# A change to a kernel

A Trainium2 kernel in raw Bass. Each change is traced through the code before it is run; then its result is given, and at the end why.

## The inputs

From the reference program:

~~~python
kernel_name = 'mk_gnn_resnorm_d4_gnn_r32_b15f36'
~~~

The reference program's inputs, by name, type and shape:

~~~text
x: float32 [3125, 128]
src: int32 [100000]
dst: int32 [100000]
edge_attr_3: float32 [100000, 3]
edge_attr_4: float32 [100000, 4]
edge_attr_8: float32 [100000, 8]
node_type_4: int32 [3125]
L0_gnn_eps: float32 []
L0_gnn_W1: float32 [128, 128]
L0_gnn_b1: float32 [128]
L0_gnn_W2: float32 [128, 128]
L0_gnn_b2: float32 [128]
L0_gnn_gamma: float32 [128]
L0_gnn_beta: float32 [128]
L1_gnn_W_up_s: float32 [32, 32]
L1_gnn_W_up_v: float32 [32, 32]
L1_gnn_W_r1: float32 [8, 8]
L1_gnn_W_r2: float32 [8, 128]
L1_gnn_W_dn_s: float32 [64, 64]
L1_gnn_W_dn_v: float32 [64, 32]
L1_gnn_W_sk_s: float32 [4, 32, 64]
L1_gnn_W_sk_v: float32 [4, 32, 32]
L2_gnn_Wq: float32 [128, 128]
L2_gnn_bq: float32 [128]
L2_gnn_Wk: float32 [128, 128]
L2_gnn_bk: float32 [128]
L2_gnn_Wv: float32 [128, 128]
L2_gnn_bv: float32 [128]
L2_gnn_gamma: float32 [128]
L2_gnn_beta: float32 [128]
L3_gnn_W1: float32 [128, 128]
L3_gnn_as1: float32 [128]
L3_gnn_ad1: float32 [128]
L3_gnn_We1: float32 [3, 128]
L3_gnn_ae1: float32 [128]
L3_gnn_b1: float32 [128]
L3_gnn_g1: float32 [128]
L3_gnn_be1: float32 [128]
L3_gnn_W2: float32 [128, 128]
L3_gnn_as2: float32 [128]
L3_gnn_ad2: float32 [128]
L3_gnn_We2: float32 [3, 128]
L3_gnn_ae2: float32 [128]
L3_gnn_b2: float32 [128]
L3_gnn_g2: float32 [128]
L3_gnn_be2: float32 [128]
L3_gnn_W3: float32 [128, 128]
L3_gnn_as3: float32 [128]
L3_gnn_ad3: float32 [128]
L3_gnn_We3: float32 [3, 128]
L3_gnn_ae3: float32 [128]
L3_gnn_b3: float32 [128]
L3_gnn_g3: float32 [128]
L3_gnn_be3: float32 [128]
~~~

## The kernel

This version passes the check below. Parts that the changes do not touch are left out, as marked.

~~~python
from contextlib import ExitStack
from itertools import count as numbers
import concourse.bass as bass
from concourse import mybir
F32 = mybir.dt.float32
I32 = mybir.dt.int32
ALU = mybir.AluOpType
ACT = mybir.ActivationFunctionType
AX = mybir.AxisListType
NODES = 3125
EDGES = 100000
D = 128
LANES = 125
BLOCKS = NODES // LANES
PER_LANE = EDGES // LANES
SLOTS = 128
GROUP = 4
PAIR = 2
GROUP_PAIRS = GROUP // PAIR
MOST_PAIRS = (EDGES + BLOCKS * (PAIR * SLOTS - 1)) // (PAIR * SLOTS)
GROUPS = -(-MOST_PAIRS // GROUP_PAIRS)
PAIRS = GROUPS * GROUP_PAIRS
TILES = PAIRS * PAIR
RECORD = 16
CHUNK = 8
# ... lines 26 to 29 left out
RADIAL = 8
FAR = -1e30
# ... lines 32 to 41 left out
RING = 4
DEEP = 8
CREDIT = DEEP
REGISTERS = numbers()
def made(k):
    return k + (CREDIT + 1)
def free(k, ring=RING):
    return k + (CREDIT + 1 - ring)
# ... lines 50 to 58 left out
def in_steps(engine, count, stages, ring=RING):
    lead = -(-max(max(lag for lag, _ in stages), ring) // ring) * ring
    def step(n):
        for lag, stage in stages:
            if 0 <= n - lag < count:
                stage(n - lag, (n - lag) % ring, (n - lag) // ring)
    for n in range(lead):
        step(n)
    first, last = CREDIT + 1 - ring - max(lag for lag, _ in stages), CREDIT + ring
    names = {c: engine.alloc_register(f"count{next(REGISTERS)}") for c in range(max(first, CREDIT + 1 - lead), last + 1)}
    with engine.Fori(lead // ring, count // ring) as i:
        for c, register in names.items():
            engine.reg_mov(register, i * ring + c)
        for turn in range(ring):
            for lag, stage in stages:
                q = turn - lag
                stage(Turn(i, ring, q, names), q % ring, i + q // ring)
    for register in names.values():
        engine.free_register(register)
    for n in range(count // ring * ring, count + lead):
        step(n)
# ... lines 80 to 90 left out
    def sbuf(self, name, shape, dtype=F32):
        return self.stack.enter_context(self.nc.sbuf_tensor(f"{self.name}_{name}", shape, dtype))
# ... lines 93 to 102 left out
def row_of(vector, partitions):
    return vector.rearrange("(a n) -> a n", a=1).to_broadcast([partitions, vector.shape[0]])
def constants(nc, m):
    with Phase(nc, "constants") as ph:
        step, whole = ph.sem("step"), ph.sem("whole")
        ramp = ph.sbuf("ramp", [128, PAIRS], I32)
# ... lines 109 to 111 left out
        def _(pool):
            chain = Chain(pool, step)
            chain(pool.memset(m.ones[:, :], 1.0))
            chain(pool.memset(m.ident[:, :], 0.0))
            chain(pool.affine_select(out=m.ident[:, :], in_=m.ident[:, :], compare_op=ALU.not_equal, fill=1.0,
# ... lines 117 to 119 left out
            chain(pool.iota(ramp[:, :], pattern=[[1, PAIRS]], base=0, channel_multiplier=0))
            chain(pool.tensor_copy(m.ramp[:, :], ramp[:, :]))
# ... lines 122 to 127 left out
def put_in_order(nc, m, name, key, row, place, pair_block, runs=False):
    with Phase(nc, name) as ph:
# ... lines 130 to 153 left out
        def _(dve):
            chain = Chain(dve, step)
            chain(dve.tensor_scalar(first_node[:, :], m.ramp[0:LANES, 0:BLOCKS], float(LANES), None, ALU.mult))
# ... lines 157 to 186 left out
            with dve.Fori(0, BLOCKS) as b:
                dve.wait_ge(step, b * 3 + before)
                dve.tensor_scalar(inside[:, :], blk[:, :], m.ramp[0:LANES, ds(b, 1)], None, ALU.is_equal)\
# ... lines 190 to 195 left out
                dve.copy_predicated(out=position[:, :], mask=inside[:, :].bitcast(I32), data=count[:, :])\
# ... lines 197 to 205 left out
            with dve.Fori(0, BLOCKS - 1) as b:
                dve.wait_ge(step, b + before)
                dve.scalar_tensor_tensor(pair_blk[:, :], m.ramp[:, 0:PAIRS], pair_end[:, ds(b, 1)], pair_blk[:, :],
# ... lines 209 to 228 left out
def scatter_records(nc, m, name, table, width, row, parts, clear):
    steps = PER_LANE // CHUNK
    with Phase(nc, name) as ph:
# ... lines 232 to 235 left out
        index = ph.sbuf("index", [LANES, 2, CHUNK], I32)
# ... lines 237 to 239 left out
        def _(dve):
            dve.memset(clear[:, :], 0.0).then_inc(cleared, 1)
            def fill(k, s, used):
# ... lines 243 to 245 left out
                for first, n, source in mine["dve"]:
                    last = dve.tensor_copy(record[:, s, :, first:first + n], source[:, ds(k * CHUNK, CHUNK), :])
                last.then_inc(by_dve, 1)
            in_steps(dve, steps, [(0, fill)], 2)
        @block.scalar
        def _(act):
            def fill(k, s, used):
# ... lines 253 to 255 left out
                act.copy(index[:, s, :], row[:, ds(k * CHUNK, CHUNK)])
                for first, n, source in mine["act"]:
                    last = act.copy(record[:, s, :, first:first + n], source[:, ds(k * CHUNK, CHUNK), :])
                last.then_inc(by_act, 1)
            in_steps(act, steps, [(0, fill)], 2)
        @block.gpsimd
        def _(pool):
            pool.wait_ge(zeros_out, 16)
            def scatter(k, s, used):
# ... lines 265 to 268 left out
                for c in range(CHUNK):
                    pool.indirect_dma_start(
                        out=table[:, :], out_offset=bass.IndirectOffsetOnAxis(ap=index[:, s, c:c + 1], axis=0),
                        in_=record[:, s, c, :], in_offset=None).then_inc(scattered[s], 16)
            in_steps(pool, steps, [(0, scatter)], 2)
# ... lines 274 to 282 left out
def one_hots(dve, m, onehot, place):
    return dve.tensor_tensor(
        onehot, m.ramp[:, 1:1 + LANES].unsqueeze(1).to_broadcast([SLOTS, GROUP, LANES]),
        place.to_broadcast([SLOTS, GROUP, LANES]), ALU.is_equal)
def gathers(pool, table, rows, index, gathered):
    for j in range(GROUP):
        pool.indirect_dma_start(out=rows[:, j, :], out_offset=None, in_=table,
                                in_offset=bass.IndirectOffsetOnAxis(ap=index[:, j:j + 1], axis=0))\
            .then_inc(gathered, 16)
def index_stage(act, m, index, source, gathered, ready):
    def stage(k, s, used):
        if not is_new(used):
            act.wait_ge(gathered[s], used * (16 * GROUP))
            act.nop(nofuse=True)
        act.copy(index[:, s, :], source[:, ds(k * GROUP, GROUP)]).then_inc(ready, 1)
    return stage
def gather_stage(pool, table, rows, index, gathered, index_ready, rows_used, ring=RING):
    def stage(k, s, used):
        pool.wait_ge(index_ready, made(k))
# ... lines 302 to 304 left out
        gathers(pool, table, rows[:, s], index[:, s], gathered[s])
# ... lines 306 to 312 left out
def add_stage(dve, m, blocks, width, sums_of_pair, summed, first_added, added):
    def stage(k, s, used):
        for p in range(GROUP_PAIRS):
            b = dve.value_load(blocks[0:1, ds(k * GROUP_PAIRS + p, 1)], min_val=0, max_val=BLOCKS - 1)
# ... lines 317 to 319 left out
            dve.wait_ge(*((added, free(k, 1)) if p == 0 else (first_added, made(k))))
            dve.tensor_tensor(m.acc[:, ds(b, 1), 0:width], m.acc[:, ds(b, 1), 0:width], sums_of_pair(s % 2, p),
                              ALU.add).then_inc(first_added if p == 0 else added, 1)
    return stage
def sum_pairs(pe, left, right, sums_of_pair, s):
    for j in range(GROUP):
        last = pe.matmul(sums_of_pair(s % 2, j // PAIR), left(j), right(j), start=j % PAIR == 0,
                         stop=j % PAIR == PAIR - 1)
    return last
def sum_neighbours(nc, m, table):
    with Phase(nc, "gin") as ph:
        gathered = software_dma_sems(nc, m, ph, RING)
        index_ready, onehot_ready, summed, first_added, added, cleared = (
            ph.sem(x) for x in ("index_ready", "onehot_ready", "summed", "first_added", "added", "cleared"))
        index = ph.sbuf("index", [SLOTS, RING, GROUP], I32)
        rows = ph.sbuf("rows", [SLOTS, RING, GROUP, D])
        onehot = ph.sbuf("onehot", [SLOTS, RING, GROUP, LANES])
        sums = ph.psum("sums", [128, 2, 512])
        block = ph.block()
        def sums_of_pair(s, p):
            return sums[0:LANES, s, p * D:(p + 1) * D]
        @block.scalar
        def _(act):
            act.sem_inc(index_ready, CREDIT)
            in_steps(act, GROUPS, [(0, index_stage(act, m, index, m.sender, gathered, index_ready))])
        @block.gpsimd
        def _(pool):
            in_steps(pool, GROUPS, [(0, gather_stage(pool, table, rows, index, gathered, index_ready, summed))])
        @block.tensor
        def _(pe):
            pe.sem_inc(summed, CREDIT)
            def sum_tiles(k, s, used):
                pe.wait_ge(gathered[s], used * (16 * GROUP) + 16 * GROUP)
                pe.wait_ge(onehot_ready, made(k))
                pe.wait_ge(added, free(k, 2))
                sum_pairs(pe, lambda j: onehot[:, s, j, :], lambda j: rows[:, s, j, :], sums_of_pair, s)\
                    .then_inc(summed, 1)
            in_steps(pe, GROUPS, [(0, sum_tiles)])
        @block.vector
        def _(dve):
            dve.memset(m.acc[:, :, 0:D], 0.0).then_inc(cleared, 1)
            dve.wait_ge(cleared, 1)
            for s in (onehot_ready, first_added, added):
                dve.sem_inc(s, CREDIT)
            in_steps(dve, GROUPS, [
                (0, match_stage(dve, m, onehot, m.record, onehot_ready, summed)),
                (1, add_stage(dve, m, m.receiver_block, D, sums_of_pair, summed, first_added, added)),
            ])
def per_node(vector):
    return vector.unsqueeze(2).to_broadcast([LANES, BLOCKS, D])
def per_column(row):
    return row.unsqueeze(1).to_broadcast([LANES, BLOCKS, D])
# ... lines 372 to 397 left out
def gin_nodes(nc, m, x, eps, w1, b1, w2, b2, gamma, beta):
    with Phase(nc, "gin_nodes") as ph:
# ... lines 400 to 422 left out
        def _(dve):
# ... lines 424 to 440 left out
            in_steps(dve, BLOCKS, [(0, copy_z), (1, add_out)], 2)
# ... lines 442 to 448 left out
        def _(pe):
# ... lines 450 to 452 left out
            def turn(b, s, used):
                pe.wait_ge(z_copied, made(b))
                pe.wait_ge(zt_ready, free(b, 2))
                pe.transpose(turned[:, s, 0:LANES], z[:, s, :], m.ident[0:LANES, 0:LANES]).then_inc(z_turned, 1)
# ... lines 457 to 464 left out
            in_steps(pe, BLOCKS, [(0, turn), (0, first), (0, second)], 2)
        @block.scalar
        def _(act):
# ... lines 468 to 478 left out
            in_steps(act, BLOCKS, [(0, copy_zt), (0, relu)], 2)
            norms.roots(act)
def projections(ph, name, src, weights, width, out_banks, evacuate, evacuator):
# ... lines 482 to 489 left out
    def dve(e, m):
# ... lines 491 to 502 left out
        in_steps(e, BLOCKS, [(0, copy)] + [(1, take)] * (evacuator == "dve"), 2)
        if evacuator == "dve":
            e.wait_ge(taken, made(BLOCKS - 1))
    def act(e, m):
# ... lines 507 to 517 left out
        in_steps(e, BLOCKS, [(0, copy_xt)] + [(1, take)] * (evacuator == "act"), 2)
    def pe(e, m):
        e.sem_inc(turned_done, CREDIT)
        e.sem_inc(multiplied, CREDIT)
        def turn(b, s, used):
            e.wait_ge(copied, made(b))
            e.wait_ge(xt_ready, free(b, 2))
            for c in range(chunks):
                last = e.transpose(turned[:, s, c * LANES:(c + 1) * LANES], x[:, s, c, :], m.ident[0:LANES, 0:LANES])
            last.then_inc(turned_done, 1)
        def multiply(b, s, used):
            e.wait_ge(xt_ready, made(b))
            e.wait_ge(taken, free(b, out_banks))
            for piece in range(pieces):
                low, high = 512 * piece, min(512 * piece + 512, width)
                for c in range(chunks):
                    last = e.matmul(outs[0:LANES, s % out_banks, piece, 0:high - low], xt[:, s, c, :],
                                    weights[c][:, low:high], start=c == 0, stop=c == chunks - 1)
            last.then_inc(multiplied, 1)
        in_steps(e, BLOCKS, [(0, turn), (0, multiply)], 2)
# ... lines 538 to 582 left out
def equivariant_sources(nc, m, table):
    with Phase(nc, "equivariant_sources") as ph:
# ... lines 585 to 589 left out
        def evacuate(b, s, outs):
            e = holder["dve"]
            e.tensor_scalar(up[:, ds(b, 1), :], outs[:, 0, 0:D], MUL ** -0.5, None, ALU.mult)
            for z in range(SPECIES):
# ... lines 594 to 596 left out
                for first, end, at in pieces:
                    values = outs[:, at // 512, at % 512:at % 512 + end - first]
                    target = m.skip[:, ds(b, 1), first:end]
                    if z == 0:
                        last = e.tensor_scalar(target, values, m.is_species[:, ds(b, 1), z], None, ALU.mult)
                    else:
                        last = e.scalar_tensor_tensor(target, values, m.is_species[:, ds(b, 1), z], target, ALU.mult,
                                                      ALU.add)
                if z < SPECIES - 1:
                    last.then_inc(part, 1)
                    e.wait_ge(part, b * (SPECIES - 1) + (z + 1))
                    e.nop(nofuse=True)
            return last
# ... lines 610 to 627 left out
def equivariant_messages(nc, m, table):
    with Phase(nc, "equivariant") as ph:
        gathered = software_dma_sems(nc, m, ph, RING)
        (index_ready, onehot_ready, record_ready, record_turned, turned_ready, hidden_summed, hidden_ready,
         weights_made, products, parts, messages_ready, summed, added, cleared) = (
            ph.sem(x) for x in ("index_ready", "onehot_ready", "record_ready", "record_turned", "turned_ready",
                                "hidden_summed", "hidden_ready", "weights_made", "products", "parts",
                                "messages_ready", "summed", "added", "cleared"))
        first_added = ph.sem("first_added")
        index = ph.sbuf("index", [SLOTS, RING, GROUP], I32)
        rows = ph.sbuf("rows", [SLOTS, RING, GROUP, D])
        onehot = ph.sbuf("onehot", [SLOTS, RING, GROUP, LANES])
        record = ph.sbuf("record", [SLOTS, RING, GROUP, RECORD])
# ... lines 641 to 649 left out
        sums = ph.psum("sums", [128, 2, GROUP_PAIRS, 2 * D])
        block = ph.block()
        def sums_of_pair(s, p):
            return sums[0:LANES, s, p, :]
        @block.scalar
        def _(act):
            for s in (index_ready, record_ready, turned_ready, hidden_ready):
# ... lines 657 to 665 left out
            def silu(k, s, used):
                act.wait_ge(hidden_summed, made(k))
                act.wait_ge(weights_made, free(k, 2))
                act.activation(hidden[:, s % 2, :], hidden_sum[0:GROUP * RADIAL, 0, 0:SLOTS], ACT.Silu,
                               scale=RADIAL ** -0.5).then_inc(hidden_ready, 1)
            in_steps(act, GROUPS, [(0, index_stage(act, m, index, m.sender, gathered, index_ready)),
                                   (1, copy_record), (1, copy_turned), (1, silu)])
        @block.gpsimd
        def _(pool):
            in_steps(pool, GROUPS, [(0, gather_stage(pool, table, rows, index, gathered, index_ready, products))])
        @block.tensor
        def _(pe):
            for s in (record_turned, hidden_summed, weights_made, summed):
                pe.sem_inc(s, CREDIT)
            def turn_record(k, s, used):
# ... lines 681 to 683 left out
                pe.transpose(radial[0:GROUP * RECORD, 0, 0:SLOTS], record[:, s, :, :].rearrange("p j w -> p (j w)"),
                             m.ident[:, :]).then_inc(record_turned, 1)
# ... lines 686 to 696 left out
            def sum_tiles(k, s, used):
                pe.wait_ge(messages_ready, made(k))
                pe.wait_ge(onehot_ready, made(k))
                pe.wait_ge(added, free(k, 2))
                sum_pairs(pe, lambda j: onehot[:, s, j, :], lambda j: message[:, s % 2, j, :], sums_of_pair, s)\
                    .then_inc(summed, 1)
            in_steps(pe, GROUPS, [(1, turn_record), (1, hide), (1, make_weights), (3, sum_tiles)])
        @block.vector
        def _(dve):
            dve.memset(m.acc[:, :, :], 0.0).then_inc(cleared, 1)
            dve.wait_ge(cleared, 1)
            for s in (onehot_ready, products, messages_ready, first_added, added):
                dve.sem_inc(s, CREDIT)
            def messages(k, s, used):
# ... lines 711 to 713 left out
                y = record[:, s, :, 5:8].unsqueeze(3).to_broadcast([SLOTS, GROUP, 3, MUL])
                w_ss, w_vs, w_vt, w_st = (weight[:, p, :, MUL * n:MUL * (n + 1)] for n in range(4))
                halves = message[:, p, :, 2 * MUL:].rearrange("p j (i h k) -> p j i h k", i=3, h=2)
                dve.wait_ge(gathered[s], used * (16 * GROUP) + 16 * GROUP)
# ... lines 718 to 733 left out
                dve.tensor_tensor(halves[:, :, :, 1, :], scalar_vt[:, p, :, :].unsqueeze(2).to_broadcast(
                    [SLOTS, GROUP, 3, MUL]), y, ALU.mult)
                dve.tensor_tensor(halves[:, :, :, 0, :], vectors, w_vs.unsqueeze(2).to_broadcast(
# ... lines 737 to 741 left out
            in_steps(dve, GROUPS, [
                (2, match_stage(dve, m, onehot, m.record, onehot_ready, summed)),
                (3, messages),
                (4, add_stage(dve, m, m.receiver_block, 2 * D, sums_of_pair, summed, first_added, added)),
# ... lines 746 to 785 left out
def attention_weights(nc, m, wq, bq, wk, bk, wv, bv):
    with Phase(nc, "attention_weights") as ph:
# ... lines 788 to 797 left out
        def _(pe):
            pe.wait_ge(loaded, 96)
            for n in range(3):
                last = pe.transpose(bank[:, n * D:(n + 1) * D], raw[:, n, :], m.ident[:, :])
            last.then_inc(turned, 1)
# ... lines 803 to 834 left out
def attention_messages(nc, m, table):
    wide = D + HEADS
    with Phase(nc, "attention") as ph:
        gathered = software_dma_sems(nc, m, ph, RING)
        (index_ready, onehot_ready, onehot_turned, turned_ready, queries_ready, parts, scores_ready, exp_ready,
         messages_ready, summed, added, cleared) = (
            ph.sem(x) for x in ("index_ready", "onehot_ready", "onehot_turned", "turned_ready", "queries_ready",
                                "parts", "scores_ready", "exp_ready", "messages_ready", "summed", "added", "cleared"))
        index = ph.sbuf("index", [SLOTS, RING, GROUP], I32)
        rows = ph.sbuf("rows", [SLOTS, RING, GROUP, 2 * D])
        onehot = ph.sbuf("onehot", [SLOTS, RING, GROUP, LANES])
        turned = ph.sbuf("turned", [LANES, RING, GROUP, SLOTS])
        product = ph.sbuf("product", [SLOTS, 2, GROUP, D])
        score = ph.sbuf("score", [SLOTS, 2, GROUP, HEADS])
        message = ph.sbuf("message", [SLOTS, RING, GROUP, wide])
        turned_bank = ph.psum("turned_bank", [128, GROUP, SLOTS])
        query_bank = ph.psum("query_bank", [128, 2, GROUP, D])
        sums = ph.psum("sums", [128, 2, 512])
        first_added = ph.sem("first_added")
        block = ph.block()
        def sums_of_pair(s, p):
            return sums[0:LANES, s, p * wide:(p + 1) * wide]
        @block.scalar
        def _(act):
            for s in (index_ready, turned_ready, exp_ready):
                act.sem_inc(s, CREDIT)
            def copy_turned(k, s, used):
                act.wait_ge(onehot_turned, made(k))
                act.wait_ge(queries_ready, free(k))
                act.copy(turned[:, s, :, :], turned_bank[0:LANES, :, :]).then_inc(turned_ready, 1)
            def exponentials(k, s, used):
# ... lines 866 to 868 left out
            in_steps(act, GROUPS, [(0, index_stage(act, m, index, m.receiver, gathered, index_ready)),
                                   (1, copy_turned), (2, exponentials)])
        @block.gpsimd
        def _(pool):
            in_steps(pool, GROUPS, [(0, gather_stage(pool, table, rows, index, gathered, index_ready,
                                                     messages_ready))])
        @block.tensor
        def _(pe):
            for s in (onehot_turned, queries_ready, summed):
                pe.sem_inc(s, CREDIT)
            def turn(k, s, used):
                pe.wait_ge(onehot_ready, made(k))
                pe.wait_ge(turned_ready, free(k, 1))
                for j in range(GROUP):
                    last = pe.transpose(turned_bank[0:LANES, j, :], onehot[:, s, j, :], m.ident[:, :])
                last.then_inc(onehot_turned, 1)
            def queries(k, s, used):
                for j in range(GROUP):
                    if j % PAIR == 0:
                        b = pe.value_load(m.sender_block[0:1, ds(k * GROUP_PAIRS + j // PAIR, 1)], min_val=0,
# ... lines 889 to 894 left out
                    last = pe.matmul(query_bank[:, s % 2, j, :], turned[:, s, j, :], m.query[:, ds(b, 1), :],
                                     start=True, stop=True)
                last.then_inc(queries_ready, 1)
            def sum_tiles(k, s, used):
                pe.wait_ge(messages_ready, made(k))
                pe.wait_ge(added, free(k, 2))
                sum_pairs(pe, lambda j: onehot[:, s, j, :], lambda j: message[:, s, j, :], sums_of_pair, s)\
                    .then_inc(summed, 1)
            in_steps(pe, GROUPS, [(1, turn), (1, queries), (3, sum_tiles)])
        @block.vector
        def _(dve):
            dve.memset(m.acc[:, :, 0:wide], 0.0).then_inc(cleared, 1)
            dve.wait_ge(cleared, 1)
            for s in (onehot_ready, scores_ready, messages_ready, first_added, added):
                dve.sem_inc(s, CREDIT)
            def scores(k, s, used):
                p = s % 2
                dve.wait_ge(gathered[s], used * (16 * GROUP) + 16 * GROUP)
# ... lines 913 to 928 left out
            def messages(k, s, used):
                dve.wait_ge(exp_ready, made(k))
                dve.nop(nofuse=True)
                dve.tensor_tensor(message[:, s, :, 0:D].rearrange("p j (h c) -> p j h c", h=HEADS),
                                  rows[:, s, :, D:2 * D].rearrange("p j (h c) -> p j h c", h=HEADS),
                                  message[:, s, :, D:wide].unsqueeze(3).to_broadcast([SLOTS, GROUP, HEADS, HEAD]),
                                  ALU.mult).then_inc(messages_ready, 1)
            in_steps(dve, GROUPS, [
                (1, match_stage(dve, m, onehot, m.sender_place, onehot_ready, summed)),
                (2, scores), (3, messages),
                (4, add_stage(dve, m, m.sender_block, wide, sums_of_pair, summed, first_added, added)),
            ])
def attention_nodes(nc, m, gamma, beta):
    with Phase(nc, "attention_nodes") as ph:
# ... lines 943 to 952 left out
        def _(dve):
# ... lines 954 to 957 left out
            for h in range(HEADS):
                at = slice(h * HEAD, (h + 1) * HEAD)
                chain(dve.tensor_tensor(r[:, :, at], m.acc[:, :, at],
                                        m.acc[:, :, D + h:D + h + 1].to_broadcast([LANES, BLOCKS, HEAD]), ALU.mult))
# ... lines 962 to 971 left out
WIDE = D + 2
def edge_logits(nc, m, layers):
    with Phase(nc, "edge_logits") as ph:
# ... lines 975 to 990 left out
        def _(dve):
# ... lines 992 to 995 left out
            for n in range(3):
                chain(dve.tensor_scalar(diagonal[:, n, :], m.ident[0:3, 0:3], factor[:, n:n + 1], None, ALU.mult))
# ... lines 998 to 1009 left out
            chain(dve.tensor_scalar(empty[:, :], m.record[:, :, 1], 0.0, FAR, ALU.is_equal, ALU.mult))
# ... lines 1011 to 1017 left out
            pe.matmul(bank[:, 0, 0:9], m.ones[0:3, :], diagonal[:, :, :].rearrange("p n a -> p (n a)"), start=True,
                      stop=True).then_inc(spread, 1)
            pe.wait_ge(asked, 2)
            pe.matmul(bank[0:LANES, 1, 0:3], m.ones[:, 0:LANES], total[:, :], start=True, stop=True)\
                .then_inc(spread, 1)
def gat_sources(nc, m, source, w, a_src, a_dst, table):
    with Phase(nc, f"gat{m.layer}_sources") as ph:
        stored, loaded, step, h_done = ph.sem("stored"), ph.sem("loaded"), ph.sem("step"), ph.sem("h_done")
        w_t = ph.sbuf("w", [D, D])
        a_src_t, a_dst_t = ph.sbuf("a_src", [LANES, D]), ph.sbuf("a_dst", [LANES, D])
        product = ph.sbuf("product", [LANES, BLOCKS, D])
        by_block = ph.sbuf("by_block", [BLOCKS, LANES])
        bank = ph.psum("bank", [128, 2, 512])
        al_d_ready, turned, copied, al_d_spread = (
            ph.sem(x) for x in ("al_d_ready", "turned", "copied", "al_d_spread"))
        block = ph.block()
        holder = {}
        def evacuate(b, s, outs):
            return holder["dve"].tensor_copy(m.h[:, ds(b, 1), 0:D], outs[:, 0, 0:D])
        dve_steps, act_steps, pe_steps = projections(ph, "h", source, [w_t], D, 2, evacuate, "dve")
        @block.vector
        def _(dve):
            holder["dve"] = dve
            chain = Chain(dve, step)
            dve_steps(dve, m)
            dve.wait_ge(loaded, 48)
            chain(dve.memset(m.h[:, :, D:D + 1], 1.0))
            chain(dve.memset(m.node_terms[:, 0:1, :], FAR))
            for a, target, done in ((a_src_t, m.h[:, :, D + 1], h_done), (a_dst_t, m.al_d[:, :], al_d_ready)):
                chain(dve.tensor_tensor(product[:, :, :], m.h[:, :, 0:D], per_column(a[:, :]), ALU.mult))
                chain(dve.tensor_reduce(target, product[:, :, :], AX.X, ALU.add))
                dve.sem_inc(done, 1)
            dve.wait_ge(turned, 1)
            chain(dve.tensor_copy(by_block[:, :], bank[0:BLOCKS, 0, 0:LANES]))
            dve.sem_inc(copied, 1)
            dve.wait_ge(al_d_spread, 1)
            chain(dve.tensor_copy(m.node_terms[:, 1:1 + PAIRS, 1], bank[0:LANES, 1, 0:PAIRS]))
        @block.scalar
        def _(act):
            act_steps(act, m)
        @block.tensor
        def _(pe):
            pe.wait_ge(loaded, 48)
            pe_steps(pe, m)
            pe.wait_ge(al_d_ready, 1)
            pe.transpose(bank[0:BLOCKS, 0, 0:LANES], m.al_d[:, :], m.ident[0:LANES, 0:LANES]).then_inc(turned, 1)
            pe.wait_ge(copied, 1)
            pe.matmul(bank[0:LANES, 1, 0:PAIRS], by_block[:, :], m.pair_is[:, :], start=True, stop=True)\
                .then_inc(al_d_spread, 1)
        @block.sync
        def _(sp):
            sp.dma_start(w_t[:, :], w).then_inc(loaded, 16)
            sp.dma_start(a_src_t[:, :], row_of(a_src, LANES)).then_inc(loaded, 16)
            sp.dma_start(a_dst_t[:, :], row_of(a_dst, LANES)).then_inc(loaded, 16)
            sp.wait_ge(h_done, 1)
            sp.dma_start(table.rearrange("(b p) f -> p b f", p=LANES), m.h[:, :, :]).then_inc(stored, 16)
            sp.wait_ge(stored, 16)
def gat_messages(nc, m, table):
    with Phase(nc, f"gat{m.layer}") as ph:
        gathered = software_dma_sems(nc, m, ph, DEEP)
        (index_ready, other_ready, other_turned, turned_ready, source_ready, masked_ready, masked_turned, found,
         with_al_d, found_alpha, top_ready, first_drop, drop_ready, scale_ready, terms_spread, edge_sum, edge_alpha,
         shift_ready, exp_ready, weighted_ready, summed, first_added, added, stored, cleared, tops_out) = (
            ph.sem(x) for x in (
                "index_ready", "other_ready", "other_turned", "turned_ready", "source_ready", "masked_ready",
                "masked_turned", "found", "with_al_d", "found_alpha", "top_ready", "first_drop", "drop_ready",
                "scale_ready", "terms_spread", "edge_sum", "edge_alpha", "shift_ready", "exp_ready",
# ... lines 1085 to 1091 stand in the diff
        source = ph.sbuf("source", [SLOTS, RING, GROUP])
        alpha = ph.sbuf("alpha", [SLOTS, 2, GROUP])
        weight = ph.sbuf("weight", [SLOTS, 2, GROUP])
        top = ph.sbuf("top", [LANES, 2, GROUP_PAIRS])
        drop = ph.sbuf("drop", [LANES, 2, GROUP_PAIRS])
        scale = ph.sbuf("scale", [LANES, RING, GROUP_PAIRS])
        run = ph.sbuf("run", [LANES, RING, GROUP_PAIRS, D + 1])
        turned_bank = ph.psum("turned_bank", [128, GROUP, SLOTS])
        masked_bank = ph.psum("masked_bank", [128, GROUP, SLOTS])
        terms_bank = ph.psum("terms_bank", [128, 2, 512])
        sums = ph.psum("sums", [128, 2, 512])
        block = ph.block()
        def sums_of_pair(s, p):
            return sums[0:LANES, s, p * (D + 1):(p + 1) * (D + 1)]
        def spread(s):
            return terms_bank[:, s, 0:2 * GROUP].rearrange("p (j t) -> p j t", t=2)
        @block.scalar
        def _(act):
            for s in (index_ready, turned_ready, scale_ready, exp_ready, stored):
                act.sem_inc(s, CREDIT)
            def turn_over(k, s, used):
                s = s % RING
                act.wait_ge(other_turned, made(k))
                act.wait_ge(terms_spread, free(k))
                act.activation(turned[:, s, :, :], turned_bank[0:LANES, :, :], ACT.Copy, bias=1.0, scale=-1.0)\
                    .then_inc(turned_ready, 1)
            def scales(k, s, used):
                act.wait_ge(drop_ready, made(k))
                act.wait_ge(added, free(k))
                act.activation(scale[:, s % RING, :], drop[:, s % 2, :], ACT.Exp).then_inc(scale_ready, 1)
            def exponentials(k, s, used):
                act.wait_ge(shift_ready, made(k))
                act.activation(weight[:, s % 2, :], weight[:, s % 2, :], ACT.Exp).then_inc(exp_ready, 1)
            def store(k, s, used):
                for p in range(GROUP_PAIRS):
                    b = act.value_load(m.receiver_block[0:1, ds(k * GROUP_PAIRS + p, 1)], min_val=0,
                                       max_val=BLOCKS - 1)
                    if p == 0:
                        act.wait_ge(added, made(k))
                        act.nop(nofuse=True)
                        act.wait_ge(stored, free(k, 1))
                        act.nop(nofuse=True)
                        act.copy(m.acc[:, ds(b, 1), 0:D + 1], run[:, s % RING, p, :]).then_inc(tops_out, 1)
                    else:
                        act.wait_ge(tops_out, k + 1)
# ... lines 1137 to 1144 stand in the diff
                act.copy(m.top[:, ds(b, 1)], m.node_terms[:, ds(end, 1), 0]).then_inc(tops_out, 1)
            act.wait_ge(tops_out, GROUPS + BLOCKS)
        @block.gpsimd
        def _(pool):
            in_steps(pool, GROUPS, [(0, gather_stage(pool, table, rows, index, gathered, index_ready, summed, DEEP))],
                     DEEP)
        @block.tensor
        def _(pe):
            for s in (other_turned, masked_turned, terms_spread, summed):
                pe.sem_inc(s, CREDIT)
            def turn(k, s, used):
# ... lines 1156 to 1162 stand in the diff
                pe.wait_ge(found, free(k, 1))
                for j in range(GROUP):
                    last = pe.transpose(masked_bank[0:LANES, j, :], masked[:, s % 2, j, :], m.ident[:, :])
                last.then_inc(masked_turned, 1)
            def spread_terms(k, s, used):
                pe.wait_ge(top_ready, made(k))
                pe.wait_ge(turned_ready, made(k))
                pe.wait_ge(shift_ready, free(k, 2))
                pe.nop(nofuse=True)
                for j in range(GROUP):
                    last = pe.matmul(spread(s % 2)[:, j, :], turned[:, s % RING, j, :],
                                     m.node_terms[:, ds(k * GROUP_PAIRS + (1 + j // PAIR), 1), :], start=True,
                                     stop=True)
                last.then_inc(terms_spread, 1)
            def sum_tiles(k, s, used):
                pe.wait_ge(weighted_ready, made(k))
# ... lines 1179 to 1185 stand in the diff
            dve.memset(run[:, RING - 1, GROUP_PAIRS - 1, :], 0.0).then_inc(cleared, 1)
            dve.memset(m.node_terms[:, 0:1, :], FAR).then_inc(cleared, 1)
            dve.wait_ge(cleared, 3)
            for s in (other_ready, source_ready, masked_ready, found, with_al_d, found_alpha, top_ready, first_drop,
                      drop_ready, edge_sum, edge_alpha, shift_ready, weighted_ready, first_added, added):
                dve.sem_inc(s, CREDIT)
            def wait(sem, value):
# ... lines 1193 to 1201 stand in the diff
                wait(gathered[s], used * (16 * GROUP) + 16 * GROUP)
                dve.tensor_tensor(source[:, s % RING, :], rows[:, s, :, D + 1],
# ... lines 1204 to 1212 stand in the diff
                wait(masked_turned, made(k))
                dve.tensor_reduce(top[:, s % 2, :], masked_bank[0:LANES, :, :].rearrange(
                    "p (q j) s -> p q (j s)", q=GROUP_PAIRS), AX.X, ALU.max).then_inc(found, 1)
            def add_al_d(k, s, used):
                wait(found, made(k))
                dve.tensor_tensor(top[:, s % 2, :], top[:, s % 2, :],
                                  m.node_terms[:, ds(k * GROUP_PAIRS + 1, GROUP_PAIRS), 1], ALU.add)\
                    .then_inc(with_al_d, 1)
            def rectify_found(k, s, used):
                wait(with_al_d, made(k))
                dve.scalar_tensor_tensor(top[:, s % 2, :], top[:, s % 2, :], 0.2, top[:, s % 2, :], ALU.mult,
                                         ALU.max).then_inc(found_alpha, 1)
            def run_top(k, s, used):
                wait(found_alpha, made(k))
                dve.tensor_tensor_scan(m.node_terms[:, ds(k * GROUP_PAIRS + 1, GROUP_PAIRS), 0],
                                       m.reset[0:LANES, ds(k * GROUP_PAIRS, GROUP_PAIRS)], top[:, s % 2, :],
                                       m.node_terms[:, ds(k * GROUP_PAIRS, 1), 0], ALU.add, ALU.max)\
                    .then_inc(top_ready, 1)
            def drops(k, s, used):
                wait(top_ready, made(k))
                wait(scale_ready, free(k, 2))
                for p in range(GROUP_PAIRS):
                    dve.scalar_tensor_tensor(drop[:, s % 2, p:p + 1], m.node_terms[:, ds(k * GROUP_PAIRS + p, 1), 0],
                                             m.reset[0:LANES, ds(k * GROUP_PAIRS + p, 1)],
                                             m.node_terms[:, ds(k * GROUP_PAIRS + (p + 1), 1), 0], ALU.add,
                                             ALU.subtract).then_inc(first_drop if p == 0 else drop_ready, 1)
            def edge_sums(k, s, used):
                wait(terms_spread, made(k))
                dve.tensor_tensor(alpha[:, s % 2, :], source[:, s % RING, :], spread(s % 2)[:, :, 1], ALU.add)\
                    .then_inc(edge_sum, 1)
            def edge_alphas(k, s, used):
                wait(edge_sum, made(k))
                dve.scalar_tensor_tensor(alpha[:, s % 2, :], alpha[:, s % 2, :], 0.2, alpha[:, s % 2, :], ALU.mult,
                                         ALU.max).then_inc(edge_alpha, 1)
            def shifts(k, s, used):
                wait(edge_alpha, made(k))
                dve.tensor_tensor(weight[:, s % 2, :], alpha[:, s % 2, :], spread(s % 2)[:, :, 0], ALU.subtract)\
                    .then_inc(shift_ready, 1)
# ... lines 1251 to 1272 stand in the diff
            ph.sem(n) for n in ("loaded", "step", "asked", "answered", "stored", "x_done"))
        totals_asked, totals_ready = ph.sem("totals_asked"), ph.sem("totals_ready")
        bias_t, gamma_t, beta_t = (ph.sbuf(n, [LANES, D]) for n in ("bias", "gamma", "beta"))
        own, peak, inverse = (ph.sbuf(n, [LANES, BLOCKS]) for n in ("own", "peak", "inverse"))
        drop = ph.sbuf("drop", [LANES, 2, BLOCKS])
        column = ph.sbuf("column", [LANES, D])
        mean, inv_std, std = (ph.sbuf(n, [LANES, D]) for n in ("mean", "inv_std", "std"))
        square = ph.sbuf("square", [LANES, BLOCKS, D])
        norms = Norms(ph, [1e-5]) if x_out is not None else None
        bank = ph.psum("bank", [128, 512])
        block = ph.block()
        @block.sync
        def _(sp):
            for tile, source in ((bias_t, bias), (gamma_t, gamma), (beta_t, beta)):
                sp.dma_start(tile[:, :], row_of(source, LANES)).then_inc(loaded, 16)
            if x_out is not None:
                sp.wait_ge(x_done, 1)
                sp.dma_start(x_out.rearrange("(b p) f -> p b f", p=LANES), m.x[:, :, :]).then_inc(stored, 16)
                sp.wait_ge(stored, 16)
        @block.vector
        def _(dve):
            chain = Chain(dve, step)
            t = target[:, :, 0:D]
            sums, exps, tops = m.acc[:, :, 0:D], m.acc[:, :, D], m.top[:, :]
            chain(dve.tensor_tensor(own[:, :], m.h[:, :, D + 1], m.al_d[:, :], ALU.add))
            chain(dve.tensor_scalar(own[:, :], own[:, :], m.mean_logit[:, m.layer:m.layer + 1], None, ALU.add))
            chain(dve.scalar_tensor_tensor(own[:, :], own[:, :], 0.2, own[:, :], ALU.mult, ALU.max))
            chain(dve.tensor_tensor(peak[:, :], own[:, :], tops, ALU.max))
            chain(dve.tensor_tensor(drop[:, 0, :], tops, peak[:, :], ALU.subtract))
            chain(dve.tensor_tensor(drop[:, 1, :], own[:, :], peak[:, :], ALU.subtract))
            dve.sem_inc(asked, 1)
            dve.wait_ge(answered, 1)
            chain(dve.tensor_tensor(exps, exps, drop[:, 0, :], ALU.mult))
            chain(dve.tensor_tensor(exps, exps, drop[:, 1, :], ALU.add))
            chain(dve.tensor_scalar(exps, exps, 1e-16, None, ALU.add))
            chain(dve.reciprocal(inverse[:, :], exps))
            chain(dve.tensor_tensor(drop[:, 0, :], drop[:, 0, :], inverse[:, :], ALU.mult))
            chain(dve.tensor_tensor(drop[:, 1, :], drop[:, 1, :], inverse[:, :], ALU.mult))
            chain(dve.tensor_tensor(sums, sums, per_node(drop[:, 0, :]), ALU.mult))
            chain(dve.tensor_tensor(square[:, :, :], m.h[:, :, 0:D], per_node(drop[:, 1, :]), ALU.mult))
            chain(dve.tensor_tensor(t, sums, square[:, :, :], ALU.add))
            dve.wait_ge(loaded, 48)
            chain(dve.tensor_tensor(t, t, per_column(bias_t[:, :]), ALU.add))
            chain(dve.scalar_tensor_tensor(t, t, 0.01, t, ALU.mult, ALU.max))
            chain(dve.tensor_reduce(column[:, :], t.rearrange("p b f -> p f b"), AX.X, ALU.add))
            dve.sem_inc(totals_asked, 1)
            dve.wait_ge(totals_ready, 1)
            chain(dve.tensor_scalar(mean[:, :], bank[0:LANES, 0:D], 1.0 / NODES, None, ALU.mult))
            chain(dve.tensor_tensor(t, t, per_column(mean[:, :]), ALU.subtract))
            chain(dve.tensor_tensor(square[:, :, :], t, t, ALU.mult))
            chain(dve.tensor_reduce(column[:, :], square[:, :, :].rearrange("p b f -> p f b"), AX.X, ALU.add))
            dve.sem_inc(totals_asked, 1)
            dve.wait_ge(totals_ready, 2)
            chain(dve.tensor_scalar(inv_std[:, :], bank[0:LANES, D:2 * D], 1.0 / NODES, 1e-5, ALU.mult, ALU.add))
            dve.sem_inc(asked, 1)
            dve.wait_ge(answered, 2)
            chain(dve.reciprocal(inv_std[:, :], std[:, :]))
            chain(dve.tensor_tensor(inv_std[:, :], inv_std[:, :], gamma_t[:, :], ALU.mult))
            chain(dve.tensor_tensor(t, t, per_column(inv_std[:, :]), ALU.mult))
            chain(dve.tensor_tensor(t, t, per_column(beta_t[:, :]), ALU.add))
            if x_out is not None:
                chain(dve.tensor_tensor(m.x[:, :, :], m.x[:, :, :], t, ALU.add))
                norms.normalize(dve, chain, m.x[:, :, :])
                dve.sem_inc(x_done, 1)
        @block.scalar
        def _(act):
# ... lines 1339 to 1352 left out
def gnn(nc, x, src, dst, edge_attr_3, edge_attr_4, edge_attr_8, node_type_4, *rest, stop=99, dump=None):
    *w, out = rest
    stack = ExitStack()
    with stack:
        m = Memory()
        m.kept = stack
        def sbuf(name, shape, dtype=F32):
            return stack.enter_context(nc.sbuf_tensor(name, shape, dtype))
        m.ident = sbuf("ident", [128, 128])
        m.ones = sbuf("ones", [128, 128])
        m.earlier = sbuf("earlier", [128, 128])
        m.ramp = sbuf("ramp", [128, PAIRS])
        m.lane = sbuf("lane", [128, 1])
        m.record = sbuf("records", [SLOTS, TILES, RECORD])
        m.sender = sbuf("sender", [SLOTS, TILES], I32)
# ... lines 1368 to 1393 left out
        with ExitStack() as layer:
            def own(name, shape, dtype=F32):
                return layer.enter_context(nc.sbuf_tensor(name, shape, dtype))
# ... lines 1397 to 1402 left out
            sources = nc.dram_tensor("equivariant_table", [NODES, D], F32, kind="Internal").ap()
            equivariant_weights(nc, m, *w[7:15], node_type_4)
            equivariant_sources(nc, m, sources)
            equivariant_messages(nc, m, sources)
# ... lines 1407 to 1409 left out
        with ExitStack() as layer:
            m.qkv = layer.enter_context(nc.sbuf_tensor("qkv", [D, 3 * D], F32))
            m.qkv_bias = layer.enter_context(nc.sbuf_tensor("qkv_bias", [LANES, 3 * D], F32))
            m.query = layer.enter_context(nc.sbuf_tensor("query", [LANES, BLOCKS, D], F32))
            sources = nc.dram_tensor("attention_table", [NODES, 2 * D], F32, kind="Internal").ap()
            attention_weights(nc, m, *w[15:21])
            attention_sources(nc, m, sources)
            attention_messages(nc, m, sources)
# ... lines 1418 to 1429 left out
        for m.layer, (wn, a_src, a_dst, _, _, bias, gamma, beta) in enumerate(gat):
            sources = nc.dram_tensor(f"gat_table{m.layer}", [NODES, WIDE], F32, kind="Internal").ap()
            gat_sources(nc, m, m.x if m.layer == 0 else gat_in, wn, a_src, a_dst, sources)
            gat_messages(nc, m, sources)
            gat_nodes(nc, m, gat_in, bias, gamma, beta, out if m.layer == 2 else None)
def edge_records(nc, m, ph, table, row, place, src, edge_attr_3, edge_attr_4, edge_attr_8):
# ... lines 1436 to 1452 left out
    scatter_records(nc, m, "scatter_by_receiver", table, RECORD, row, [
        (0, 1, src_f[:, :].unsqueeze(2)),
        (1, 1, place[:, :].unsqueeze(2)),
# ... lines 1456 to 1459 left out
    with Phase(nc, "sender_index") as last:
        copied = last.sem("copied")
        block = last.block()
        @block.vector
        def _(dve):
            dve.tensor_copy(m.sender[:, :], m.record[:, :, 0]).then_inc(copied, 1)
            dve.wait_ge(copied, 1)
def sender_records(nc, m, ph, table, row, place, dst):
# ... lines 1468 to 1480 left out
    scatter_records(nc, m, "scatter_by_sender", table, 2, row, [
        (0, 1, dst_f[:, :].unsqueeze(2)),
        (1, 1, place[:, :].unsqueeze(2)),
    ], m.sender_place[:, :, :].rearrange("p t w -> p (t w)"))
    with Phase(nc, "receiver_index") as last:
        copied = last.sem("copied")
        block = last.block()
# ... lines 1488 to 1505 left out
~~~

## The check

Each version is built for the chip and then run in the instruction-level simulator with its race detector on. The run must end, and the outputs must be finite and agree with the reference within bounds. A version can fail by a data race, a semaphore race, a deadlock, NaN or inf, wrong values, a read of memory that it has not written, or a refusal by the build. The simulator fills memory that was never written with NaN and refuses most reads of bytes that still belong to an earlier tile.

## Change 1, to the kernel above

~~~diff
--- before.py
+++ after.py
@@ -1085,7 +1085,7 @@
                 "weighted_ready", "summed", "first_added", "added", "stored", "cleared", "tops_out"))
         index = ph.sbuf("index", [SLOTS, DEEP, GROUP], I32)
         rows = ph.sbuf("rows", [SLOTS, DEEP, GROUP, WIDE])
-        other = ph.sbuf("other", [SLOTS, RING, GROUP, LANES])
+        other = ph.sbuf("other", [SLOTS, DEEP, GROUP, LANES])
         turned = ph.sbuf("turned", [LANES, RING, GROUP, SLOTS])
         masked = ph.sbuf("masked", [SLOTS, 2, GROUP, LANES])
         weighted = ph.sbuf("weighted", [SLOTS, 2, GROUP, LANES])
@@ -1137,8 +1137,8 @@
                         act.nop(nofuse=True)
                         act.copy(m.acc[:, ds(b, 1), 0:D + 1], run[:, s % RING, p, :]).then_inc(stored, 1)
             act.wait_ge(cleared, 3)
-            in_steps(act, GROUPS, [(3, exponentials), (0, index_stage(act, m, index, m.sender, gathered, index_ready)),
-                                   (0, turn_over), (2, scales), (5, store)], DEEP)
+            in_steps(act, GROUPS, [(0, index_stage(act, m, index, m.sender, gathered, index_ready)),
+                                   (0, turn_over), (6, store), (3, exponentials), (2, scales)], DEEP)
             act.wait_ge(top_ready, made(GROUPS - 1))
             with act.Fori(0, BLOCKS) as b:
                 end = act.value_load(m.pairs_end[0:1, ds(b, 1)], min_val=0, max_val=PAIRS)
@@ -1156,7 +1156,7 @@
                 pe.wait_ge(other_ready, made(k))
                 pe.wait_ge(turned_ready, free(k, 1))
                 for j in range(GROUP):
-                    last = pe.transpose(turned_bank[0:LANES, j, :], other[:, s % RING, j, :], m.ident[:, :])
+                    last = pe.transpose(turned_bank[0:LANES, j, :], other[:, s, j, :], m.ident[:, :])
                 last.then_inc(other_turned, 1)
             def turn_masked(k, s, used):
                 pe.wait_ge(masked_ready, made(k))
@@ -1179,7 +1179,7 @@
                 pe.wait_ge(added, free(k, 2))
                 sum_pairs(pe, lambda j: weighted[:, s % 2, j, :], lambda j: rows[:, s, j, 0:D + 1], sums_of_pair, s)\
                     .then_inc(summed, 1)
-            in_steps(pe, GROUPS, [(4, sum_tiles), (2, spread_terms), (1, turn_masked), (0, turn)], DEEP)
+            in_steps(pe, GROUPS, [(0, turn), (1, turn_masked), (4, sum_tiles), (2, spread_terms)], DEEP)
         @block.vector
         def _(dve):
             dve.memset(m.acc[:, :, 0:D + 1], 0.0).then_inc(cleared, 1)
@@ -1193,9 +1193,9 @@
                 dve.wait_ge(sem, value)
                 dve.nop(nofuse=True)
             def match(k, s, used):
-                wait(other_turned, free(k))
+                wait(other_turned, free(k, DEEP))
                 dve.tensor_tensor(
-                    other[:, s % RING, :, :], m.ramp[:, 1:1 + LANES].unsqueeze(1).to_broadcast([SLOTS, GROUP, LANES]),
+                    other[:, s, :, :], m.ramp[:, 1:1 + LANES].unsqueeze(1).to_broadcast([SLOTS, GROUP, LANES]),
                     m.record[:, ds(k * GROUP, GROUP), 1:2].to_broadcast([SLOTS, GROUP, LANES]), ALU.not_equal)\
                     .then_inc(other_ready, 1)
             def sources(k, s, used):
@@ -1204,9 +1204,8 @@
                                   m.edge_logit[:, m.layer, ds(k * GROUP, GROUP)], ALU.add).then_inc(source_ready, 1)
             def mask(k, s, used):
                 wait(source_ready, made(k))
-                wait(other_ready, made(k))
                 wait(masked_turned, free(k, 2))
-                dve.scalar_tensor_tensor(masked[:, s % 2, :, :], other[:, s % RING, :, :], FAR,
+                dve.scalar_tensor_tensor(masked[:, s % 2, :, :], other[:, s, :, :], FAR,
                                          source[:, s % RING, :].unsqueeze(2).to_broadcast([SLOTS, GROUP, LANES]),
                                          ALU.mult, ALU.add).then_inc(masked_ready, 1)
             def find(k, s, used):
@@ -1251,22 +1250,24 @@
             def weigh(k, s, used):
                 wait(exp_ready, made(k))
                 wait(summed, free(k, 2))
-                dve.scalar_tensor_tensor(weighted[:, s % 2, :, :], other[:, s % RING, :, :], 0.0,
+                dve.scalar_tensor_tensor(weighted[:, s % 2, :, :], other[:, s, :, :], 0.0,
                                          weight[:, s % 2, :].unsqueeze(2).to_broadcast([SLOTS, GROUP, LANES]),
                                          ALU.is_equal, ALU.mult).then_inc(weighted_ready, 1)
-            def accumulate(k, s, used):
-                s4 = s % RING
+            def add_first(k, s, used):
                 wait(summed, made(k))
                 wait(scale_ready, made(k))
                 wait(stored, free(k))
-                for p in range(GROUP_PAIRS):
-                    wait(*((added, free(k, 1)) if p == 0 else (first_added, made(k))))
-                    old = run[:, (s4 - 1) % RING, GROUP_PAIRS - 1, :] if p == 0 else run[:, s4, p - 1, :]
-                    dve.scalar_tensor_tensor(run[:, s4, p, :], old, scale[:, s4, p:p + 1], sums_of_pair(s % 2, p),
-                                             ALU.mult, ALU.add).then_inc(first_added if p == 0 else added, 1)
+                dve.scalar_tensor_tensor(run[:, s % RING, 0, :], run[:, (s - 1) % RING, GROUP_PAIRS - 1, :],
+                                         scale[:, s % RING, 0:1], sums_of_pair(s % 2, 0), ALU.mult, ALU.add)\
+                    .then_inc(first_added, 1)
+            def add_second(k, s, used):
+                wait(first_added, made(k))
+                dve.scalar_tensor_tensor(run[:, s % RING, 1, :], run[:, s % RING, 0, :], scale[:, s % RING, 1:2],
+                                         sums_of_pair(s % 2, 1), ALU.mult, ALU.add).then_inc(added, 1)
             in_steps(dve, GROUPS, [
-                (2, find), (3, edge_sums), (2, add_al_d), (3, edge_alphas), (2, rectify_found), (3, shifts),
-                (2, run_top), (1, sources), (2, drops), (1, mask), (0, match), (3, weigh), (4, accumulate)], DEEP)
+                (1, sources), (2, find), (0, match), (2, add_al_d), (3, edge_sums), (1, mask), (2, rectify_found),
+                (3, edge_alphas), (4, weigh), (2, run_top), (3, shifts), (5, add_first), (2, drops),
+                (5, add_second)], DEEP)
 def gat_nodes(nc, m, target, bias, gamma, beta, x_out=None):
     with Phase(nc, f"gat{m.layer}_nodes") as ph:
         loaded, step, asked, answered, stored, x_done = (
~~~

### Trace

1. The hunks in order.
- `other` goes from RING (4) to DEEP (8) slots.
- Act stages become index 0, turn_over 0, store 6 (was 5), exponentials 3, scales 2.
- `turn` reads `other[:, s, j, :]`.
- PE order becomes turn 0, turn_masked 1, sum_tiles 4, spread_terms 2.
- `match` waits `free(k, DEEP)` on `other_turned` and writes slot s.
- `mask` loses `wait(other_ready, made(k))` and reads slot s.
- `weigh` reads slot s and moves from lag 3 to 4.
- `accumulate` splits into `add_first` and `add_second`, both at lag 5; the wait `(added, free(k, 1))` is gone. The DVE stage list is reordered.

2. Numbers. MOST_PAIRS = (100000 + 25·255)//256 = 415, so GROUPS = 208 = 26·8. `in_steps` with ring 8 has lead 8: steps 0 to 7 are unrolled, the loop covers 8 to 207, and the rest is unrolled. `made(k)` = k+9 means group k is done. `free(k, r)` = k+9−r means group k−r is done.

3. Could the register table miss a value? `names` spans 1 to 16. `add_first` at q = −5 asks for `free(k)`, c = 0, which is outside. `Turn` is left out. The earlier version already used `act.wait_ge(tops_out, k + 1)` at q = −5, c = −4, also outside the table. A value outside the table is therefore no new kind of operand.

4. Do 8 slots of `other` match on every side? `match`, `turn`, `mask` and `weigh` all use s with ring 8. `match(8)` waits for `other_turned` of group 0. `weigh(0)` was issued at DVE step 4, and `add_first(0)` at step 5 waits `summed` for group 0, which needs `weighted_ready` for group 0. That precedes `match(8)` at step 8, so the overwrite is ordered.

5. Does `mask` still have its read-after-write order? At step 1 the order is sources(0), match(1), mask(0). `match(0)` was issued in step 0, before sources(0). `mask(0)` waits `source_ready` at 9, which is the completion of sources(0). VectorE is strict FIFO, and the passing scatter code puts one `last.then_inc(by_dve, 1)` behind several copies. The later instruction's increment therefore covers `match(0)`. The same holds at k = 100 and k = 207, since sources(k) always follows match(k). This suspicion closes on `wait(source_ready, made(k))`.

6. Can the engines block each other? Take DVE step n.
- find(n−2) needs turn_masked(n−2), at PE step n−1 behind turn(n−1), which needs match(n−1), already issued.
- edge_sums(n−3) needs spread_terms(n−3), at PE step n−1 behind sum_tiles(n−5), which needs weigh(n−5) from DVE step n−1 and `added` n−7 from step n−2.
- weigh(n−4) needs exponentials(n−4), at Act step n−1. Ahead of it stand turn_over(n−1), which needs other_turned n−1 and terms_spread n−5, and store(n−7), whose `added` came at step n−2.
- add_first(n−5) needs summed n−5 (PE step n−1), scale n−5 (Act step n−3) and stored n−9 (Act step n−3).
- Gathers reuse rows after `summed` k−8, well behind.

Every need points to an earlier step, so no cycle appears.

7. The two-slot buffers.
- `weight`: shifts(k) at step k+3 follows weigh(k−2) at step k+2.
- `weighted`: `wait(summed, free(k, 2))` guards it.
- `sums`: `pe.wait_ge(added, free(k, 2))` keeps PE off the bank DVE reads.
- `terms_bank`: `shift_ready` with `free(k, 2)` does the same.
- `scale`: `act.wait_ge(added, free(k))` guards four slots.
- `run`: `wait(stored, free(k))` guards the overwrite of group k−4.

8. The removed `added` wait. `add_first(k)` reads `run[:, (s - 1) % RING, GROUP_PAIRS - 1, :]`, which `add_second(k−1)` writes as the last instruction of the previous DVE step. Which wait now covers that completion? In a middle step, n = 105: add_second(99) ends step 104. Step 105 then issues sources(104), and mask(104) waits for `source_ready` of 104. By FIFO, that completion covers add_second(99), so add_first(100) is safe.

9. The first trip: add_first(0) at step 5 reads slot 3, pair 1, set by the memset of `run[:, RING - 1, GROUP_PAIRS - 1, :]` and covered by `cleared` at 3. It is safe.

10. The last trips, where the other stages run out.
- Step 208: sources(207) and mask(207) still run, so add_first(203) is covered.
- Step 209: find(207) then add_al_d(207) waiting `found`; add_first(204) is covered.
- Step 210: edge_sums(207) then edge_alphas(207) waiting `edge_sum`; add_first(205) is covered. It ends with add_second(205).
- Step 211: only weigh(207), add_first(206), add_second(206) remain.
- Step 212: only add_first(207), add_second(207) remain.

11. Step 211 in detail. add_first(206) reads slot 205 % 4 = 1, pair 1, written by add_second(205). weigh(207) waits exp_ready 207 and summed 205. add_first(206) waits summed 206, scale_ready 206 and `stored` for group 202. sum_tiles(206) waits only for `added` of group 204; scales(206) for `added` of 202. None requires add_second(205). weigh(207) is an intervening instruction, but no wait before add_first(206) needs its completion.

12. Step 212 is barer. add_second(206) writes `run[:, 2, 1, :]`, and the next DVE engine instruction, add_first(207), reads it. Its waits are:
- summed 207, where sum_tiles(207) needs weighted_ready 207 (issued before add_second(206)) and `added` 205;
- scale_ready 207, which needs `added` 203;
- `stored` 203.

None needs `added` 206. The `nop` after each wait is handled by the sequencer. The Trainium skill's VectorE page says the DRAIN does not make a same-engine read-after-write safe without a semaphore. The question stays open in the code, so this is an unordered write and read of `run`.

13. Is the second half of the pair ordered? `add_second` has `wait(first_added, made(k))`, so its read of `run[:, s % RING, 0, :]` is ordered. Only the carry between groups lacks cover.

14. Space: `other` grows by 4·4·125·4 = 8000 bytes per partition. The total cannot be formed because allocations are left out. PSUM is unchanged.

15. Weighing. No cycle, stale slot or bank conflict was found. The carry through `run` is ordered by accident while other DVE stages still run, and unordered at groups 206 and 207 on every schedule, since no semaphore path exists. The unformed space total is the lesser risk. The forecast is a data race on `run` at the tail of the first `gat_messages`.

Verdict before the run: it fails with a data race (chance of passing: 8 in 100).

### Result

The version failed with a data race.

~~~text
RaceCondition: Single-core race (core 0)
READ(gat0_run) without proper synchronization with prior op WRITE(gat0_run) which is DVE instruction #8814, but this READ is only synchronized with DVE instructions through #8813.
Prior Instruction I-9520 : DVE TensorScalarPtr out=[dt.float32@gat0_run_set+387:[[1032, 125], [1, 129]]] in=[dt.float32@gat0_run_set+258:[[1032, 125], [1, 129]], dt.float32@gat0_scale_set+3:[[8, 125], [1, 1]], dt.float32@gat0_sums_set+641:[[1024, 125], [1, 129]]] op0=AluOpType.mult reverse0=False op1=AluOpType.add reverse1=False apply_transpose=False is_tensor_scalar_addr=False is_scalar_tensor_tensor=True is_tensor_tensor_scan=False negate_second_output=False  update:S[gat0_added]++1
Current Instruction I-9532 : DVE TensorScalarPtr out=[dt.float32@gat0_run_set+516:[[1032, 125], [1, 129]]] in=[dt.float32@gat0_run_set+387:[[1032, 125], [1, 129]], dt.float32@gat0_scale_set+4:[[8, 125], [1, 1]], dt.float32@gat0_sums_set:[[1024, 125], [1, 129]]] op0=AluOpType.mult reverse0=False op1=AluOpType.add reverse1=False apply_transpose=False is_tensor_scalar_addr=False is_scalar_tensor_tensor=True is_tensor_tensor_scan=False negate_second_output=False  update:S[gat0_first_added]++1
~~~

## Trying a fix

Steps 11 and 8 found it. Offset 387 = 258 + 129 is slot 1, pair 1 of `run`: add_second(205), DVE #8814; the read is add_first(206), covered only through #8813. The repair restores the dropped `wait(added, free(k, 1))`, which also covers group 207.

~~~diff
--- before.py
+++ after.py
@@ -1258,4 +1258,5 @@
                 wait(scale_ready, made(k))
                 wait(stored, free(k))
+                wait(added, free(k, 1))
                 dve.scalar_tensor_tensor(run[:, s % RING, 0, :], run[:, (s - 1) % RING, GROUP_PAIRS - 1, :],
                                          scale[:, s % RING, 0:1], sums_of_pair(s % 2, 0), ALU.mult, ALU.add)\
~~~

`added` starts at 8 and gains one per add_second, so k + 8 is reached exactly when group k − 1 is complete; for group 0 the credit passes. The awaited add_second stands earlier in the same queue, so no cycle arises, and no space is used. The fault showed at step 211 of the first `gat_messages`, after its steady state had run. What remains is a hidden fault in the last stores or a later phase, a small risk. Chance of passing: 92 in 100.

The patched version passed the check.

The pass confirms that `wait(added, free(k, 1))` closes the reported read and, under the same check, the one of group 207; the patched version was not run on a chip. It cures the fault: the wait counts the completion of `add_second(k−1)`. The change's deeper `other`, new stage orders and the split all stay. The printed code shows no other place to mend.

## Why change 1 failed

By the Trainium skill's VectorE page, program order does not make a same-engine read-after-write safe. The check asks for an explicit drain or for a wait that proves, directly or through another engine's waits, the completion of the write or of a later engine instruction in its queue. Before the change, `(added, free(k, 1)) if p == 0` in `accumulate` supplied that.

On a chip (not run), that page says one intervening operation removed the measured staleness, which `weigh(207)` supplies. `add_second(206)` and `add_first(207)` have none between them, so harm there depends on how late `summed` arrives.

The trace in hindsight. The forecast was right, and by the real cause. Steps 8 and 10 to 12 decided it, and they hold: cover from other stages while they run, then none once only `weigh` is left.

Step 3 closed on a left-out `Turn`. The patched version passes with the same `stored` operand and the same stage orders, which settles that doubt along with step 6's deadlock and step 14's space. The pair of step 12 was never reported, since the run stopped at the earlier one.

To carry over. When a wait on an engine's own earlier output is dropped from a software pipeline and other stages' waits cover that write in the middle steps, check the fill and drain steps too, where some of those stages do not run.
